# A change to a kernel

A Trainium2 kernel in raw Bass. Each change is traced through the code before it is run; then its result is given, and at the end why.

## The kernel

This version passes the check below. Parts that the changes do not touch are left out, as marked.

~~~python
from contextlib import ExitStack
import numpy as np
import concourse.bass as bass
from concourse import mybir
F32 = mybir.dt.float32
F32R = mybir.dt.float32r
BF16 = mybir.dt.bfloat16
U8 = mybir.dt.uint8
I32 = mybir.dt.int32
I16 = mybir.dt.int16
ALU = mybir.AluOpType
ACT = mybir.ActivationFunctionType
AX = mybir.AxisListType
P = 128
LN_EPS = 1e-5
BIG = 2.0 ** 100
FAR = 2.0 ** 17
class Step:
    def __init__(self, ctx, nc, name, by=1):
        self.sem, self.by, self.count, self.waited = ctx.enter_context(nc.semaphore(name)), by, 0, {}
    def did(self, instruction):
        instruction.then_inc(self.sem, self.by)
        self.count += self.by
def need(engine, step, count=None):
    count = step.count if count is None else count
    if count > step.waited.get(engine, 0):
        engine.wait_ge(step.sem, count)
        step.waited[engine] = count
class Queue:
    def __init__(self, engine):
        self.engine, self.kept = engine, []
    def _keep(self, call, args, kwargs):
        entry = Entry(call, args, kwargs)
        self.kept.append(entry)
        return entry
    def matmul(self, *args, **kwargs):
        return self._keep(self.engine.matmul, args, kwargs)
    def transpose(self, *args, **kwargs):
        return self._keep(self.engine.transpose, args, kwargs)
    def wait_ge(self, *args):
        return self._keep(self.engine.wait_ge, args, {})
    def write(self, masked):
        for entry in self.kept:
            kwargs = dict(entry.kwargs)
            unmasked = kwargs.pop("unmasked", {})
            if not masked:
                if unmasked is None:
                    continue
                kwargs.update(unmasked)
            instruction = entry.call(*entry.args, **kwargs)
            for sem, by in entry.raised:
                instruction.then_inc(sem, by)
class Entry:
    def __init__(self, call, args, kwargs):
        self.call, self.args, self.kwargs, self.raised = call, args, kwargs, []
    def then_inc(self, sem, by):
        self.raised.append((sem, by))
def build(nc, x, ctxT, pad, pad_c_in, mask, maskT, WqT_in, WkT_in, WvT_in, WoT_in, bo, wgT_in, W1, b1T_in, W2, b2, out):
    pe, dve, act, pool, sp = nc.tensor, nc.vector, nc.scalar, nc.gpsimd, nc.sync
    NB, L, E = x.shape
    NE, _, F = W1.shape
    D = 16
    H = E // D
    TT = L // P
    KC = E // P
    NT = NB * TT
    HALF = 4 * D
    MQ = H * HALF // P
    MF = F // P
    OQ = 4
    OS = P // OQ
    SCALE = 1.0 / float(np.sqrt(D))
    TS = 256
    TOP = 2
    REGION = NT * P + TS
    EXTRA = (TOP * NT * P - NE) // TS
    NTILE = NE + EXTRA
    MORE = NT * P // TS - 1
    assert TT == 2 and KC == 2 and H == 16 and MQ == 8
    x_d = x.rearrange("n (t p) e -> n p t e", p=P)
    c_d = ctxT.rearrange("n (k p) l -> n p k l", p=P)
    m_d = mask.rearrange("n (t p) k -> n p t k", p=P)
    mT_d = maskT.rearrange("n (t p) q -> n p t q", p=P)
    out_d = out.rearrange("n (t p) e -> p (n t) e", p=P)
    lists = nc.dram_tensor("lists", [NE * REGION, E], F32, kind="Internal").ap()
    results = nc.dram_tensor("results", [NTILE * TS, E], F32, kind="Internal").ap()
    top = ExitStack()
    with top:
        def step(name, by=1):
            return Step(top, nc, name, by)
        def sb(ctx, name, shape, dt=F32):
            return ctx.enter_context(nc.sbuf_tensor(name, shape, dt))
        ident = sb(top, "ident", [P, P])
        x2 = sb(top, "x2", [P, NT, E])
        b1T = sb(top, "b1T", [P, NE * MF])
        less = sb(top, "less", [P, NE, NE])
        base = sb(top, "base", [P, NE])
        place = sb(top, "place", [P, NT, NE])
        chosen = sb(top, "chosen", [P, NT, NE], BF16)
        weight = sb(top, "weight", [P, NT, NE])
        run = sb(top, "run", [P, NE], BF16)
        onesb = sb(top, "onesb", [P, P], BF16)
        zero = sb(top, "zero", [P, TS // P, E])
        w1_in = [sb(top, "w1_in0", [P, KC, F])]
        w2_in = [sb(top, "w2_in0", [P, MF, E])]
        A = ExitStack()
        bank = [A.enter_context(nc.psum_tensor(f"bank{i}", [P, 512], F32)) for i in range(8)]
        s1_bank, s2_bank, pv_bank = bank[0:2], bank[2:4], bank[4]
        MISC = (5, 6, 7)
        WqT = [sb(A, f"WqT{i}", [P, KC, E], F32R) for i in range(2)]
        WkT = [sb(A, f"WkT{i}", [P, KC, E], F32R) for i in range(2)]
        WvT = [sb(A, f"WvT{i}", [P, KC, E], F32R) for i in range(2)]
        WoT = [sb(A, f"WoT{i}", [P, KC, E], F32R) for i in range(2)]
        WgT = sb(A, "WgT", [P, KC, NE])
        bo_b = sb(A, "bo_b", [P, E])
        padB = sb(A, "padB", [P, NT])
        padR = sb(A, "padR", [P, NB, L], BF16)
        identb = sb(A, "identb", [P, P], BF16)
        before = sb(A, "before", [P, P], BF16)
# ... lines 120 to 128 left out
        mv = [sb(A, f"mv{i}", [P, TT, 2]) for i in range(2)]
        ve = [sb(A, f"ve{i}", [P, TT]) for i in range(2)]
        rstd = [sb(A, f"rstd{i}", [P, TT]) for i in range(2)]
# ... lines 132 to 135 left out
        Q = [sb(A, f"Q{i}", [P, MQ, L], F32R) for i in range(3)]
        K = [sb(A, f"K{i}", [P, MQ, L], F32R) for i in range(3)]
        V = [sb(A, f"V{i}", [P, TT, H, OS]) for i in range(3)]
# ... lines 139 to 158 left out
        pool_c = step("pool_c")
# ... lines 160 to 165 left out
        dve_ln, pool_ln, pool_x2 = step("dve_ln"), step("pool_ln"), step("pool_x2")
        dve_gate, act_gate = step("dve_gate"), step("act_gate")
# ... lines 168 to 173 left out
        ld_w.did(act.dma_start(pad_r[:].rearrange("p n l -> p (n l)"), pad.rearrange("(o n) l -> o (n l)", o=1)
                               .to_broadcast([P, NB * L])))
        made = {}
        def load(n):
            need(sp, dve_ln)
            need(sp, pool_ln)
            need(sp, pool_x2)
            need(sp, act_misc)
            need(sp, dve_lo)
            need(sp, act_bq)
            need(sp, dve_bk)
            ld_c[n % 2].did(sp.dma_start(cin[n % 2][:], c_d[n]))
            ld_x[n % 2].did(sp.dma_start(xin[n % 2][:], x_d[n]))
            ld_m[n % 2].did(sp.dma_start(min_[n % 2][:, 0], m_d[n]))
            ld_m[n % 2].did(sp.dma_start(min_[n % 2][:, 1], mT_d[n]))
        load(0)
        ld_masks.did(sp.dma_start(masks_in[:], mask.rearrange("n q k -> (n q k)").rearrange("(p f) -> p f", p=P)))
        load(1)
        pool_c.did(pool.memset(ident[:], 0.0))
        pool_c.did(pool.memset(half[:], -0.5))
        pool_c.did(pool.memset(nbig[:], -BIG))
        pool_c.did(pool.memset(less[:], 1.0))
        pool_c.did(pool.memset(before[:], 1.0))
        pool_c.did(pool.memset(onesb[:], 1.0))
        pool_c.did(pool.memset(run[:], 0.0))
        pool_c.did(pool.memset(zero[:], 0.0))
        for e in range(NE):
            pool_c.did(pool.memset(base[:, e:e + 1], float(e * REGION)))
        need(pool, pool_c)
        pool_c.did(pool.affine_select(out=ident[:], in_=ident[:], compare_op=ALU.not_equal, fill=1.0, base=0,
                                      pattern=[[-1, P]], channel_multiplier=1))
        pool_c.did(pool.affine_select(out=less[:], in_=less[:], compare_op=ALU.is_gt, fill=0.0, base=0,
                                      pattern=[[1, NE], [-1, NE]], channel_multiplier=0))
        pool_c.did(pool.affine_select(out=before[:], in_=before[:], compare_op=ALU.is_gt, fill=0.0, base=0,
                                      pattern=[[1, P]], channel_multiplier=-1))
        for i in range(3):
            pool_c.did(pool.memset(V[i][:, :, :, D:], 0.0))
        need(pool, pool_c)
        for i in range(3):
            pool_c.did(pool.memset(V[i][:, :, :, D:D + 1], 1.0))
        need(sp, pool_c)
        for e in range(NE):
            st_zero.did(sp.dma_start(lists[e * REGION:e * REGION + TS, :].rearrange("(t p) e -> p t e", p=P), zero[:]))
        ld_w1[0].did(sp.dma_start(w1_in[0][:], W1[0].rearrange("(k p) f -> p k f", p=P)))
        ld_w2[0].did(sp.dma_start(w2_in[0][:], W2[0].rearrange("(m p) d -> p m d", p=P)))
        need(dve, pool_c)
        i4 = ident[:].rearrange("p (a c d) -> p a c d", c=4, d=D)
        dve_c.did(dve.tensor_reduce(rows16[:], ident[:].rearrange("p (a h) -> p h a", h=D), AX.X, ALU.add))
        dve_c.did(dve.tensor_reduce(rowsm[:], i4[:, :, 0:2, :].rearrange("p a c d -> p a (c d)"), AX.XY, ALU.add))
        dve_c.did(dve.tensor_copy(identb[:], ident[:]))
        need(dve, dve_c)
# ... lines 225 to 247 left out
        def take():
            if not turns:
                turns.append(given.pop(0))
            b = turns.pop(0)
            for stage, count in readers[b]:
                need(pe, stage, count)
            return b
        def claim():
            while not turns:
                yield
            return take()
        def give(b):
            readers[b] = ((act_misc, act_misc.count), (dve_misc, dve_misc.count))
            given.append(b)
        def parts(src, hi, lo):
            act_misc.did(act.activation(hi, src, ACT.Copy))
            need(dve, act_misc)
            dve_misc.did(dve.tensor_tensor(lo, src, hi.bitcast(F32), ALU.subtract))
# ... lines 266 to 272 left out
        need(pe, dve_misc)
        dve_misc.did(dve.tensor_scalar(padB[:], pad_c[:], BIG, None, ALU.mult))
        dve_misc.did(dve.tensor_scalar(padR[:], pad_r[:], BIG, -2.0 * BIG, ALU.mult, ALU.add))
        weights_done = dve_misc.count
        first.close()
        for engine in (act, dve, pool):
# ... lines 279 to 284 left out
        flat = [[sb(A, f"flat{w}{i}", [P, KC, L], F32R) for i in range(2)] for w in range(2)]
        nmax = [sb(A, f"nmax{i}", [P, H, TT]) for i in range(2)]
        mrep = sb(A, "mrep", [P, TT, 2, 4, H])
        mT = [sb(A, f"mT{i}", [P, L], F32R) for i in range(2)]
        prob = [sb(A, f"prob{i}", [P, TT, L]) for i in range(3)]
        OT = [[sb(A, f"OT{i}{q}", [P, L]) for q in range(H // OQ)] for i in range(2)]
        rden = sb(A, "rden", [P, H])
        ao = sb(A, "ao", [P, TT, E])
        aT = [sb(A, f"aT{i}", [P, KC, L], F32R) for i in range(2)]
        x2n = [sb(A, f"x2n{i}", [P, TT, E]) for i in range(2)]
        yT = sb(A, "yT", [P, KC, L])
        lg = sb(A, "lg", [P, TT, NE])
        mx = sb(A, "mx", [P, TT])
        sm = sb(A, "sm", [P, TT])
        gate = sb(A, "gate", [P, TT, NE])
        larger = sb(A, "larger", [P, TT, NE, NE])
        equal = sb(A, "equal", [P, TT, NE, NE])
        rank = sb(A, "rank", [P, TT, NE])
        off = sb(A, "off", [P, TT, NE])
        ends = sb(A, "ends", [P, 2, TT])
        rows = [sb(A, f"rows{i}", [P, 2, TT], I32) for i in range(2)]
        pool_c.did(pool.memset(mrep[:], 0.0))
        def wait_made(tag):
            while tag not in made:
                yield
            for stage, count in made[tag]:
                need(pe, stage, count)
        read = {}
        def turn_rows(source, src, tag, dst):
            while source not in made:
                yield
# ... lines 316 to 335 left out
        def split_ctx(n):
            need(act, ld_c[n % 2])
            need(act, pe_misc, read.get(("c", n - 1), 0))
            act_misc.did(act.activation(cT[0][:], cin[n % 2][:], ACT.Copy))
            need(dve, ld_c[n % 2])
            need(dve, act_misc)
            dve_lo.did(dve.tensor_tensor(cT[1][:], cin[n % 2][:], cT[0][:].bitcast(F32), ALU.subtract))
            here = ((act_misc, act_misc.count), (dve_lo, dve_lo.count))
            yield
            made["c", n] = here
        def product(o, lhs, rhs):
            terms = [(lhs[a], rhs[c], kc) for kc in range(KC) for a, c in ((0, 0), (0, 1), (1, 0))]
            for j, (l, r, kc) in enumerate(terms):
                i = pe.matmul(o, l(kc), r(kc), start=(j == 0), stop=(j == len(terms) - 1))
            return i
        def norm(n, which, src, dst, last_read):
            need(dve, pool_ln)
            for t in range(TT):
                dve_ln.did(dve.bn_stats(stats[which][:, t], src[:, t]))
            yield
            need(dve, dve_ln)
            for t in range(TT):
                dve_ln.did(dve.bn_aggr(mv[which][:, t], stats[which][:, t]))
            need(pool, dve_ln)
            pool_ln.did(pool.tensor_scalar(ve[which][:], mv[which][:, :, 1], LN_EPS, None, ALU.add))
            need(pool, pool_ln)
            pool_ln.did(pool.tensor_tensor(rstd[which][:], ve[which][:], half[:], ALU.pow))
            here = pool_ln.count
            yield
            yield
            need(dve, pool_ln, here)
            need(dve, pe_misc, read.get(last_read, 0))
            for t in range(TT):
                dve_ln.did(dve.tensor_scalar(dst[:, t], src[:, t], mv[which][:, t, 0:1], rstd[which][:, t:t + 1],
                                             ALU.subtract, ALU.mult))
            here = ((dve_ln, dve_ln.count),)
            yield
            made[("xn", "x2n")[which], n] = here
        def norm1(n):
            need(dve, ld_x[n % 2])
            need(pool, ld_x[n % 2])
            need(pool, ld_w)
            for t in range(TT):
                pool_x2.did(pool.tensor_tensor(x2[:, n * TT + t], xin[n % 2][:, t], bo_b[:], ALU.add))
            yield from norm(n, 0, xin[n % 2], xn, ("xn", n - 1))
        def masks(n):
            need(act, ld_m[n % 2])
            need(act, dve_misc, weights_done)
            need(act, pe_s1, max(n - 2, 0) * H)
            for t in range(TT):
                act_bq.did(act.activation(Bq[n % 3][:, t], min_[n % 2][:, 0, t], ACT.Identity, bias=nbig[:],
# ... lines 387 to 389 left out
            need(dve, ld_m[n % 2])
            need(dve, pe_s2, max(n - 2, 0) * H)
            dve_bk.did(dve.scalar_tensor_tensor(
                Bk[n % 3][:], min_[n % 2][:, 1], BIG, padR[:, n:n + 1].to_broadcast([P, TT, L]), ALU.mult, ALU.add))
            yield
            need(dve, act_bq, here)
# ... lines 396 to 404 left out
            dve_misc.did(dve.tensor_tensor(nanb[:, n * TT:(n + 1) * TT], free_[:], free_[:], ALU.subtract))
        def project(n, which, w, src):
            tag = (("x", "c")[which], n)
            while tag not in made:
# ... lines 409 to 424 left out
            made[("q", "k")[which], n] = here
        def heads_rows(n, which, pick, m0, dst):
            tag = (("q", "k")[which], n)
            while tag not in made:
# ... lines 429 to 485 left out
        def head(g):
            n, h = divmod(g, H)
            return n, h, slice((h % 2) * HALF, (h % 2 + 1) * HALF), h // 2
        def scores_for_max(g):
            n, h, r, m = head(g)
            b = s1_bank[g % 2]
            for stage, count in ready[n]:
                need(pe, stage, count)
            need(pe, dve_max, max(g - 1, 0))
            pe.matmul(b[:], identb[:], Bq[n % 3][:].rearrange("p t l -> p (t l)"), start=True, stop=False,
                      unmasked=None)
            for t in range(TT):
                i = pe.matmul(b[:, t * L:(t + 1) * L], Q[n % 3][r, m, t * P:(t + 1) * P], K[n % 3][r, m, :],
                              start=False, stop=(t == TT - 1), unmasked=dict(start=True, stop=True))
            pe_s1.did(i)
        def take_max(g):
            n, h, _, _ = head(g)
            need(dve, pe_s1, g + 1)
            if h == 0:
                need(dve, dve_misc)
            dve_max.did(dve.tensor_reduce(nmax[n % 2][:, h, :], s1_bank[g % 2][:].rearrange("p (t k) -> p t k", t=TT),
                                          AX.X, ALU.max, negate=True))
# ... lines 508 to 522 left out
        def exponentials(g):
            need(act, pe_s2, g + 1)
            need(act, pe_pv, max(g - 2, 0))
            act_exp.did(act.activation(prob[g % 3][:].rearrange("p t l -> p (t l)"), s2_bank[g % 2][:], ACT.Exp,
                                       scale=SCALE))
# ... lines 528 to 540 left out
        def copy_out(g):
            n, h, _, _ = head(g)
            need(dve, pe_pv, g + 1)
            need(dve, pe_misc, read.get(("OT", n - 2), 0))
            dve_ot.did(dve.tensor_copy(OT[n % 2][h // OQ][:], pv_bank[:, 0:L]))
# ... lines 546 to 592 left out
        def route(n):
# ... lines 594 to 607 left out
            def over(v):
                return v.rearrange("p (t o) -> p t o", o=1).to_broadcast([P, TT, NE])
# ... lines 610 to 640 left out
            T = slice(n * TT, (n + 1) * TT)
# ... lines 642 to 655 left out
            need(dve, dve_gate)
            dve_gate.did(dve.tensor_tensor(weight[:, T], chosen[:, T], lg[:], ALU.mult))
            yield
            need(dve, pe_misc, here)
            dve_misc.did(dve.tensor_tensor(place[:, T], bank[b][:, 0:TT * NE].rearrange("p (t e) -> p t e", e=NE),
                                           base[:].rearrange("p (o e) -> p o e", o=1).to_broadcast([P, TT, NE]),
                                           ALU.add))
            give(b)
            for t in range(TT):
                need(dve, dve_gate)
                dve_gate.did(dve.tensor_tensor(run[:], run[:], chosen[:, n * TT + t], ALU.add))
            yield
            need(dve, dve_misc)
            dve_gate.did(dve.scalar_tensor_tensor(off[:], chosen[:, T], -FAR, place[:, T], ALU.mult, ALU.add))
            need(dve, dve_gate)
            dve_gate.did(dve.tensor_reduce(ends[:, 0], off[:], AX.X, ALU.min))
            need(dve, dve_gate)
            dve_gate.did(dve.tensor_tensor(off[:], chosen[:, T], place[:, T], ALU.mult))
            need(dve, dve_gate)
            dve_gate.did(dve.tensor_reduce(ends[:, 1], off[:], AX.X, ALU.max))
            need(dve, dve_gate)
            need(dve, st_list[n % 2])
            dve_gate.did(dve.tensor_scalar(rows[n % 2][:, 0], ends[:, 0], FAR, None, ALU.add))
            dve_gate.did(dve.tensor_copy(rows[n % 2][:, 1], ends[:, 1]))
            yield
            yield
            need(pool, dve_gate)
            need(pool, dve_ln)
            need(pool, st_zero)
            for t in range(TT):
                for k in range(TOP):
                    if t or k:
                        yield
                    st_list[n % 2].did(pool.indirect_dma_start(
                        out=lists, out_offset=bass.IndirectOffsetOnAxis(ap=rows[n % 2][:, k, t:t + 1], axis=0),
                        in_=x2n[n % 2][:, t], in_offset=None))
        LAG2, LAGV = 19, 20
        starts = {}
        def at(g, piece):
            starts.setdefault(g, []).append(piece)
        for n in range(NB):
            g0 = (n - 1) * H
# ... lines 698 to 718 left out
        NG = NB * H
        going = []
        for g in range(min(starts), max(starts) + 2 * H):
# ... lines 722 to 736 left out
            for piece in starts.get(g, []):
                p = piece()
                if next(p, "end") != "end":
                    going.append(p)
        assert not going
        with nc.tensor.If(hidden_keys):
# ... lines 743 to 747 left out
        for engine in (sp, act, dve, pe, pool):
            for stage in (act_bq, dve_bk, dve_lo, pe_misc, dve_misc, act_misc, pe_pv, pe_s2, act_exp, dve_ln, dve_gate, dve_ot, pool_ln,
                          pool_x2):
                need(engine, stage)
        w1_in.append(sb(top, "w1_in1", [P, KC, F]))
        w2_in.append(sb(top, "w2_in1", [P, MF, E]))
        W1p = [[sb(top, f"W1p{i}{q}", [P, KC, F], F32R) for q in range(2)] for i in range(2)]
        W2p = [[sb(top, f"W2p{i}{q}", [P, MF, E], F32R) for q in range(2)] for i in range(2)]
        b2_in = [sb(top, f"b2_in{i}", [P, E]) for i in range(4)]
        b1c = [sb(top, f"b1c{i}", [P, MF]) for i in range(3)]
        xg = [sb(top, f"xg{i}", [P, TS // P, E]) for i in range(2)]
        xgT = [[sb(top, f"xgT{i}{q}", [P, KC, TS], F32R) for q in range(2)] for i in range(2)]
        hf = [sb(top, f"hf{i}", [P, 2, TS]) for i in range(2)]
        hp = [[sb(top, f"hp{i}{q}", [P, MF, TS], F32R) for q in range(2)] for i in range(2)]
        y = [sb(top, f"y{i}", [P, TS // P, E]) for i in range(2)]
        x_bank = [top.enter_context(nc.psum_tensor("x_bank", [P, 512], F32))]
        h_bank = [top.enter_context(nc.psum_tensor(f"h_bank{i}", [P, 2, TS], F32)) for i in range(4)]
        y_bank = [top.enter_context(nc.psum_tensor(f"y_bank{i}", [P, TS // P, E], F32)) for i in range(2)]
        n_bank = top.enter_context(nc.psum_tensor("n_bank", [P, NE], F32))
        count = sb(top, "count", [P, NE])
        steps = sb(top, "steps", [P, NE, MORE])
        extra = sb(top, "extra", [P, NE])
        prod = sb(top, "prod", [P, NE, NE])
        pre = sb(top, "pre", [P, NE])
        upto = sb(top, "upto", [P, NE])
        last = sb(top, "last", [P, 1])
        number = sb(top, "number", [P, EXTRA])
        over_ = sb(top, "over_", [P, EXTRA, NE])
        past = sb(top, "past", [P, EXTRA, NE])
        tile_e = sb(top, "tile_e", [P, EXTRA])
        tile_s = sb(top, "tile_s", [P, EXTRA])
        table = sb(top, "table", [P, 2, EXTRA], I32)
        zrow = sb(top, "zrow", [P, NE], I32)
        place_ = sb(top, "place_", [P, NT, NE])
        beyond = sb(top, "beyond", [P, NT, NE])
        shift = sb(top, "shift", [P, 2, NE])
        low = sb(top, "low", [P, NT])
        is_k = sb(top, "is_k", [P, 2, NT, NE])
        picked = sb(top, "picked", [P, NT, NE])
        found = sb(top, "found", [P, 2, NT])
        gates = sb(top, "gates", [P, 2, NT])
        index = sb(top, "index", [P, 2, NT], I32)
        dve_r, pool_r, pe_r = step("dve_r"), step("pool_r"), step("pe_r")
        ld_xg = [step(f"ld_xg{i}", 16) for i in range(2)]
        ld_b2 = [step(f"ld_b2{i}", 16) for i in range(4)]
        act_w, dve_w1, dve_w2 = step("act_w"), step("dve_w1"), step("dve_w2")
        pe_xg, act_xg, dve_xg = step("pe_xg"), step("act_xg"), step("dve_xg")
        pe_h, act_h, dve_h = step("pe_h"), step("act_h"), step("dve_h")
        pe_y, dve_y = step("pe_y"), step("dve_y")
        dve_b1, act_b1, act_hi = step("dve_b1"), step("act_b1"), step("act_hi")
        st_y = step("st_y", 16)
        ld_r = [step(f"ld_r{i}", 16) for i in range(4)]
        dve_o = step("dve_o")
        st_out = step("st_out", 16)
        for k in range(MORE):
            pool_r.did(pool.memset(steps[:, :, k:k + 1], float(TS * (k + 1))))
        for k in range(EXTRA):
            pool_r.did(pool.memset(number[:, k:k + 1], float(k)))
        def tables():
            def row(v, shape):
                return v.rearrange("p (o e) -> p o e", o=1).to_broadcast(shape)
            def col(v, shape):
                return v.rearrange("p (e o) -> p e o", o=1).to_broadcast(shape)
            pe_r.did(pe.matmul(n_bank[:], onesb[:], run[:], start=True, stop=True))
            need(dve, pe_r)
# ... lines 813 to 815 left out
            need(dve, dve_r)
            dve_r.did(dve.tensor_tensor(zrow[:], count[:], base[:], ALU.add))
            yield
            need(dve, dve_r)
            dve_r.did(dve.tensor_tensor(steps[:], col(count[:], [P, NE, MORE]), steps[:], ALU.is_gt))
            yield
            need(dve, dve_r)
            dve_r.did(dve.tensor_reduce(extra[:], steps[:], AX.X, ALU.add))
            yield
            need(dve, dve_r)
# ... lines 826 to 840 left out
            full = [P, EXTRA, NE]
            dve_r.did(dve.tensor_tensor(over_[:], row(upto[:], full), col(number[:], full), ALU.is_le))
            yield
            need(dve, dve_r)
            dve_r.did(dve.tensor_reduce(tile_e[:], over_[:], AX.X, ALU.add))
            yield
            need(dve, dve_r)
            dve_r.did(dve.tensor_tensor(past[:], over_[:], row(extra[:], full), ALU.mult))
            yield
            need(dve, dve_r)
            dve_r.did(dve.tensor_reduce(tile_s[:], past[:], AX.X, ALU.add))
            yield
            need(dve, dve_r)
            dve_r.did(dve.tensor_tensor(tile_s[:], number[:], tile_s[:], ALU.subtract))
            yield
            need(dve, dve_r)
            dve_r.did(dve.tensor_scalar(tile_s[:], tile_s[:], 1.0, float(TS), ALU.add, ALU.mult))
            yield
            need(dve, dve_r)
            dve_r.did(dve.scalar_tensor_tensor(table[:, 0], tile_e[:], float(REGION), tile_s[:], ALU.mult, ALU.add))
            yield
            need(dve, dve_r)
            dve_r.did(dve.tensor_copy(table[:, 1], tile_e[:]))
            yield
            need(dve, dve_r)
            table_done.append(dve_r.count)
            bt = base[:].rearrange("p (o e) -> p o e", o=1).to_broadcast([P, NT, NE])
            dve_r.did(dve.tensor_tensor(place_[:], place[:], bt, ALU.subtract))
            yield
            need(dve, dve_r)
            dve_r.did(dve.tensor_scalar(shift[:, 0], base[:], TS / REGION, None, ALU.mult))
            yield
            need(dve, dve_r)
            dve_r.did(dve.tensor_scalar(shift[:, 1], pre[:], float(TS), float((NE - 1) * TS), ALU.mult, ALU.add))
            yield
            need(dve, dve_r)
            dve_r.did(dve.tensor_tensor(shift[:, 1], shift[:, 1], shift[:, 0], ALU.subtract))
            yield
            need(dve, dve_r)
            dve_r.did(dve.tensor_scalar(beyond[:], place_[:], float(TS), None, ALU.is_ge))
            yield
            need(dve, dve_r)
            wide = [P, NT, NE]
            dve_r.did(dve.tensor_tensor(beyond[:], beyond[:], row(shift[:, 1], wide), ALU.mult))
            yield
            need(dve, dve_r)
            dve_r.did(dve.tensor_tensor(place_[:], place_[:], row(shift[:, 0], wide), ALU.add))
            yield
            need(dve, dve_r)
            dve_r.did(dve.tensor_tensor(place_[:], place_[:], beyond[:], ALU.add))
            yield
            need(dve, dve_r)
            dve_r.did(dve.scalar_tensor_tensor(beyond[:], chosen[:], -FAR, place[:], ALU.mult, ALU.add))
            yield
            need(dve, dve_r)
            dve_r.did(dve.tensor_reduce(low[:], beyond[:], AX.X, ALU.min))
            yield
            need(dve, dve_r)
            dve_r.did(dve.tensor_tensor(is_k[:, 0], beyond[:], col(low[:], wide), ALU.is_equal))
            yield
            need(dve, dve_r)
            dve_r.did(dve.tensor_tensor(is_k[:, 1], chosen[:], is_k[:, 0], ALU.subtract))
            yield
            need(dve, dve_r)
            for k in range(TOP):
                dve_r.did(dve.tensor_tensor(picked[:], is_k[:, k], place_[:], ALU.mult))
                yield
                need(dve, dve_r)
                dve_r.did(dve.tensor_reduce(found[:, k], picked[:], AX.X, ALU.add))
                yield
                need(dve, dve_r)
                dve_r.did(dve.tensor_copy(index[:, k], found[:, k]))
                yield
                need(dve, dve_r)
                dve_r.did(dve.tensor_tensor(picked[:], is_k[:, k], weight[:], ALU.mult))
                yield
                need(dve, dve_r)
                dve_r.did(dve.tensor_reduce(gates[:, k], picked[:], AX.X, ALU.add))
                yield
                need(dve, dve_r)
        W1_d = W1.rearrange("e (k p) f -> e p k f", p=P)
        W2_d = W2.rearrange("e (m p) d -> e p m d", p=P)
        b2_d = b2.rearrange("(o e) d -> o e d", o=1)
        where = {}
        def load_weights(i):
            k = i % 2
            if i < NE:
                w1, w2, bb = W1_d[i], W2_d[i], b2_d[:, i, :]
            else:
                e = where[i][1]
                w1, w2 = (w[bass.ds(e, 1)].rearrange("o p a b -> (o p) a b") for w in (W1_d, W2_d))
                bb = b2_d[:, bass.ds(e, 1), :].rearrange("o u d -> o (u d)")
            if i > 1:
                need(sp, dve_w1, 2 * (i - 1))
            ld_w1[k].did(sp.dma_start(w1_in[k][:], w1))
            if i > 1:
                need(sp, dve_w2, 2 * (i - 1))
            ld_w2[k].did(sp.dma_start(w2_in[k][:], w2))
            need(sp, dve_y)
            ld_b2[i % 4].did(sp.dma_start(b2_in[i % 4][:], bb.to_broadcast([P, E])))
        def load_rows(i):
            k = i % 2
            if i >= NE:
                need(sp, dve_r, table_done[0])
                where[i] = (sp.value_load(table[0:1, 0, i - NE:i - NE + 1], min_val=0, max_val=NE * REGION - TS),
                            sp.value_load(table[0:1, 1, i - NE:i - NE + 1], min_val=0, max_val=NE - 1))
            if i == 0:
                need(sp, st_list[0])
                need(sp, st_list[1])
                need(sp, st_zero)
                ld_b2[0].did(sp.dma_start(b2_in[0][:], b2_d[:, 0, :].to_broadcast([P, E])))
            if i == NE:
                need(sp, ld_xg[0])
                need(sp, ld_xg[1])
                for e in range(NE):
                    z = sp.value_load(zrow[0:1, e:e + 1], min_val=e * REGION, max_val=e * REGION + REGION - TS)
                    st_zero.did(sp.dma_start(lists[bass.ds(z, TS), :].rearrange("(t p) e -> p t e", p=P), zero[:]))
                need(sp, st_zero)
            rows_ = lists[i * REGION:i * REGION + TS, :] if i < NE else lists[bass.ds(where[i][0], TS), :]
            need(sp, pe_xg)
            ld_xg[k].did(sp.dma_start(xg[k][:], rows_.rearrange("(t p) e -> p t e", p=P)))
        def split(i, which, part):
            src, dst, ld, stage, reader = ((w1_in, W1p, ld_w1, dve_w1, pe_h), (w2_in, W2p, ld_w2, dve_w2, pe_y))[which]
            k = i % 2
            n = src[k].shape[1] // 2
            c = slice(part * n, (part + 1) * n)
            read_ = (MF // 2, 1)[which] * max(i - 1, 0)
            need(act, ld[k])
            need(act, reader, read_)
            act_w.did(act.activation(dst[k][0][:, c], src[k][:, c], ACT.Copy))
            yield
            need(dve, ld[k])
            need(dve, reader, read_)
            need(dve, act_w)
            stage.did(dve.tensor_tensor(dst[k][1][:, c], src[k][:, c], dst[k][0][:, c].bitcast(F32), ALU.subtract))
        def turn_tile(i):
            k = i % 2
            need(pe, ld_xg[k])
            need(pe, dve_xg)
            for kc in range(KC):
                for t in range(TS // P):
                    ins = pe.transpose(x_bank[0][:, kc * TS + t * P:kc * TS + (t + 1) * P],
                                       xg[k][:, t, kc * P:(kc + 1) * P], ident[:])
            pe_xg.did(ins)
            need(act, pe_xg)
            need(act, pe_h)
            v = x_bank[0][:].rearrange("p (k l) -> p k l", k=KC)
            act_xg.did(act.activation(xgT[k][0][:], v, ACT.Copy))
            need(dve, act_xg)
            dve_xg.did(dve.tensor_tensor(xgT[k][1][:], v, xgT[k][0][:].bitcast(F32), ALU.subtract))
        def bias1(i):
            if i < NE:
                return b1T[:, i * MF:(i + 1) * MF]
            e = dve.value_load(table[0:1, 1, i - NE:i - NE + 1], min_val=0, max_val=NE - 1)
            need(dve, act_h, (i - 2) * MF)
            need(dve, act_b1)
            dve_b1.did(dve.tensor_copy(b1c[i % 3][:], b1T[:, bass.ds(e * MF, MF)]))
            return b1c[i % 3][:]
        def hidden(i, pair):
            k = i % 2
            b = h_bank[pair]
            need(pe, act_h, max(act_h.count - 6, 0))
            if pair == 0:
                need(pe, dve_w1)
# ... lines 1005 to 1012 left out
        def gelu(i, pair, bias):
            need(act, pe_h, i * (MF // 2) + pair + 1)
            need(act, dve_h, max(dve_h.count - 1, 0))
            need(act, act_hi, max(act_hi.count - 1, 0))
            need(act, dve_b1, max(i - NE + 1, 0))
            for u in range(2):
                m = 2 * pair + u
                act_h.did(act.activation(hf[pair % 2][:, u], h_bank[pair][:, u], ACT.Gelu, bias=bias[:, m:m + 1]))
        def hidden_parts(i, pair):
            k = i % 2
            c = slice(2 * pair, 2 * pair + 2)
            need(act, act_h)
            need(act, pe_y)
            act_hi.did(act.activation(hp[k][0][:, c], hf[pair % 2][:], ACT.Copy))
            need(dve, act_hi)
            dve_h.did(dve.tensor_tensor(hp[k][1][:, c], hf[pair % 2][:], hp[k][0][:, c].bitcast(F32), ALU.subtract))
        def outputs(i, t):
            k = i % 2
            need(pe, dve_h, h_done[i])
            need(pe, dve_w2, 2 * (i + 1))
            need(pe, dve_y)
            terms = [(m, a, c) for m in range(MF) for a, c in ((0, 0), (0, 1), (1, 0))]
            for j, (m, a, c) in enumerate(terms):
                ins = pe.matmul(y_bank[k][:, t, :], hp[k][a][:, m, t * P:(t + 1) * P], W2p[k][c][:, m, :],
                                start=(j == 0), stop=(j == len(terms) - 1))
            if t == TS // P - 1:
                pe_y.did(ins)
        def store(i):
            k = i % 2
            need(dve, pe_y, i + 1)
            need(dve, ld_b2[i % 4])
            need(dve, st_y)
            for t in range(TS // P):
                dve_y.did(dve.tensor_tensor(y[k][:, t], y_bank[k][:, t], b2_in[i % 4][:], ALU.add))
            need(sp, dve_y)
            st_y.did(sp.dma_start(results[i * TS:(i + 1) * TS, :].rearrange("(t p) e -> p t e", p=P), y[k][:]))
        h_done = {}
        table_done = []
        load_weights(1)
        load_rows(0)
        load_rows(1)
        for j, which in ((0, 0), (0, 1), (1, 0)):
            for part in range(2):
                for _ in split(j, which, part):
                    pass
        need(act, pe_misc)
# ... lines 1059 to 1061 left out
        next_bias = bias1(0)
        for i in range(NTILE + 1):
            if i < NTILE:
                bias, next_bias = next_bias, None
                for pair in range(MF // 2):
                    hidden(i, pair)
                    gelu(i, pair, bias)
                    which, j = (0, i + 1) if pair < 2 else (1, i)
                    s = split(j, which, pair % 2) if 0 < i and j < NTILE else iter(())
                    hidden_parts(i, pair)
                    next(s, None)
                    next(s, None)
                    for _ in range(2):
                        next(working, None)
                    if pair == 1 and i + 1 < NTILE:
                        turn_tile(i + 1)
                        next_bias = bias1(i + 1)
                    if pair == 2 and i + 2 < NTILE:
                        load_rows(i + 2)
                    if pair == 3 and i + 2 < NTILE:
                        load_weights(i + 2)
                h_done[i] = dve_h.count
            if i:
                for t in range(TS // P):
                    outputs(i - 1, t)
                store(i - 1)
        got = [[sb(top, f"got{k}{j}", [P, E]) for j in range(4)] for k in range(TOP)]
        need(pool, st_y)
        need(pool, dve_r)
        def gather(T):
            need(pool, dve_o)
            for k in range(TOP):
                ld_r[T % 4].did(pool.indirect_dma_start(
                    out=got[k][T % 4][:], out_offset=None, in_=results,
                    in_offset=bass.IndirectOffsetOnAxis(ap=index[:, k, T:T + 1], axis=0)))
        for T in range(3):
            gather(T)
        for T in range(NT):
            if T + 3 < NT:
                gather(T + 3)
            need(dve, ld_r[T % 4])
            for k in range(TOP):
                need(dve, dve_o)
                dve_o.did(dve.scalar_tensor_tensor(x2[:, T], got[k][T % 4][:], gates[:, k, T:T + 1], x2[:, T],
                                                   ALU.mult, ALU.add))
            if T % 4 == 3:
                need(sp, dve_o)
                st_out.did(sp.dma_start(out_d[:, T - 3:T + 1], x2[:, T - 3:T + 1]))
        need(sp, st_out)
def kernel(x, ctx_1024, mask_BxS2_bf1, mask_BxSxS2_bf1, L0_xattn_Wq, L0_xattn_Wk, L0_xattn_Wv, L0_xattn_Wo,
           L0_xattn_bo, L0_ffn_w_gate, L0_ffn_W1, L0_ffn_b1, L0_ffn_W2, L0_ffn_b2):
    import concourse.bacc as bacc
    from concourse.bass_utils import run_bass_kernel_spmd
    tokens, p = mask_BxS2_bf1.size, P
    named = dict(x=x, ctxT=ctx_1024.transpose(0, 2, 1), pad=mask_BxS2_bf1,
                 pad_c_in=mask_BxS2_bf1.reshape(tokens // p, p).T, mask=mask_BxSxS2_bf1,
                 maskT=mask_BxSxS2_bf1.transpose(0, 2, 1), WqT_in=L0_xattn_Wq.T, WkT_in=L0_xattn_Wk.T,
                 WvT_in=L0_xattn_Wv.T, WoT_in=L0_xattn_Wo.T, bo=L0_xattn_bo, wgT_in=L0_ffn_w_gate.T, W1=L0_ffn_W1,
                 b1T_in=L0_ffn_b1.reshape(-1, p).T, W2=L0_ffn_W2, b2=L0_ffn_b2)
    nc = bacc.Bacc("TRN2", target_bir_lowering=False, num_devices=1)
    arrays, args = {}, {}
    for name, a in named.items():
        a = np.ascontiguousarray(a)
        if a.dtype == bool:
            a = a.view(np.uint8)
        arrays[f"in_{name}"] = a
        args[name] = nc.dram_tensor(f"in_{name}", a.shape, mybir.dt.from_np(a.dtype), kind="ExternalInput").ap()
    out = nc.dram_tensor("out_0", np.shape(x), F32, kind="ExternalOutput").ap()
    build(nc, out=out, **args)
    r = run_bass_kernel_spmd(nc, [arrays], core_ids=[0])
    return r.results[0]["out_0"]
~~~

## The check

Each version is built for the chip and then run in the instruction-level simulator with its race detector on. The run must end, and the outputs must be finite and agree with the reference within bounds. A version can fail by a data race, a semaphore race, a deadlock, NaN or inf, wrong values, a read of memory that it has not written, or a refusal by the build. The simulator fills memory that was never written with NaN and refuses most reads of bytes that still belong to an earlier tile.

## Change 1, to the kernel above

~~~diff
--- before.py
+++ after.py
@@ -82,8 +82,10 @@
     m_d = mask.rearrange("n (t p) k -> n p t k", p=P)
     mT_d = maskT.rearrange("n (t p) q -> n p t q", p=P)
     out_d = out.rearrange("n (t p) e -> p (n t) e", p=P)
-    lists = nc.dram_tensor("lists", [NE * REGION, E], F32, kind="Internal").ap()
-    results = nc.dram_tensor("results", [NTILE * TS, E], F32, kind="Internal").ap()
+    W = E + 2
+    NONE = 2.0 ** 20
+    lists = nc.dram_tensor("lists", [NE * REGION, W], F32, kind="Internal").ap()
+    results = nc.dram_tensor("results", [TOP * NT * P + 1, E], F32, kind="Internal").ap()
     top = ExitStack()
     with top:
         def step(name, by=1):
@@ -100,7 +102,8 @@
         weight = sb(top, "weight", [P, NT, NE])
         run = sb(top, "run", [P, NE], BF16)
         onesb = sb(top, "onesb", [P, P], BF16)
-        zero = sb(top, "zero", [P, TS // P, E])
+        zero = sb(top, "zero", [P, TS // P, W])
+        ids = sb(top, "ids", [P, NT], I32)
         w1_in = [sb(top, "w1_in0", [P, KC, F])]
         w2_in = [sb(top, "w2_in0", [P, MF, E])]
         A = ExitStack()
@@ -196,7 +199,9 @@
         pool_c.did(pool.memset(before[:], 1.0))
         pool_c.did(pool.memset(onesb[:], 1.0))
         pool_c.did(pool.memset(run[:], 0.0))
-        pool_c.did(pool.memset(zero[:], 0.0))
+        pool_c.did(pool.memset(zero[:, :, 0:E + 1], 0.0))
+        pool_c.did(pool.memset(zero[:, :, E + 1:W], NONE))
+        pool_c.did(pool.iota(ids[:], pattern=[[TOP * P, NT]], base=1, channel_multiplier=TOP))
         for e in range(NE):
             pool_c.did(pool.memset(base[:, e:e + 1], float(e * REGION)))
         need(pool, pool_c)
@@ -291,7 +296,7 @@
         rden = sb(A, "rden", [P, H])
         ao = sb(A, "ao", [P, TT, E])
         aT = [sb(A, f"aT{i}", [P, KC, L], F32R) for i in range(2)]
-        x2n = [sb(A, f"x2n{i}", [P, TT, E]) for i in range(2)]
+        x2n = [sb(A, f"x2n{i}", [P, TT, W]) for i in range(2)]
         yT = sb(A, "yT", [P, KC, L])
         lg = sb(A, "lg", [P, TT, NE])
         mx = sb(A, "mx", [P, TT])
@@ -366,7 +371,7 @@
             need(dve, pool_ln, here)
             need(dve, pe_misc, read.get(last_read, 0))
             for t in range(TT):
-                dve_ln.did(dve.tensor_scalar(dst[:, t], src[:, t], mv[which][:, t, 0:1], rstd[which][:, t:t + 1],
+                dve_ln.did(dve.tensor_scalar(dst[:, t, 0:E], src[:, t], mv[which][:, t, 0:1], rstd[which][:, t:t + 1],
                                              ALU.subtract, ALU.mult))
             here = ((dve_ln, dve_ln.count),)
             yield
@@ -674,6 +679,11 @@
             need(dve, dve_gate)
             dve_gate.did(dve.tensor_reduce(ends[:, 1], off[:], AX.X, ALU.max))
             need(dve, dve_gate)
+            dve_gate.did(dve.tensor_copy(x2n[n % 2][:, :, E], ids[:, T]))
+            dve_gate.did(dve.tensor_tensor(off[:], chosen[:, T], base[:].rearrange("p (o e) -> p o e", o=1)
+                                           .to_broadcast([P, TT, NE]), ALU.mult))
+            need(dve, dve_gate)
+            dve_gate.did(dve.tensor_reduce(x2n[n % 2][:, :, E + 1], off[:], AX.X, ALU.add))
             need(dve, st_list[n % 2])
             dve_gate.did(dve.tensor_scalar(rows[n % 2][:, 0], ends[:, 0], FAR, None, ALU.add))
             dve_gate.did(dve.tensor_copy(rows[n % 2][:, 1], ends[:, 1]))
@@ -755,7 +765,8 @@
         W2p = [[sb(top, f"W2p{i}{q}", [P, MF, E], F32R) for q in range(2)] for i in range(2)]
         b2_in = [sb(top, f"b2_in{i}", [P, E]) for i in range(4)]
         b1c = [sb(top, f"b1c{i}", [P, MF]) for i in range(3)]
-        xg = [sb(top, f"xg{i}", [P, TS // P, E]) for i in range(2)]
+        xg = [sb(top, f"xg{i}", [P, TS // P, W]) for i in range(2)]
+        slot = [sb(top, f"slot{i}", [P, TS // P], I32) for i in range(4)]
         xgT = [[sb(top, f"xgT{i}{q}", [P, KC, TS], F32R) for q in range(2)] for i in range(2)]
         hf = [sb(top, f"hf{i}", [P, 2, TS]) for i in range(2)]
         hp = [[sb(top, f"hp{i}{q}", [P, MF, TS], F32R) for q in range(2)] for i in range(2)]
@@ -776,17 +787,14 @@
         past = sb(top, "past", [P, EXTRA, NE])
         tile_e = sb(top, "tile_e", [P, EXTRA])
         tile_s = sb(top, "tile_s", [P, EXTRA])
+        twice = sb(top, "twice", [P, EXTRA])
         table = sb(top, "table", [P, 2, EXTRA], I32)
         zrow = sb(top, "zrow", [P, NE], I32)
-        place_ = sb(top, "place_", [P, NT, NE])
         beyond = sb(top, "beyond", [P, NT, NE])
-        shift = sb(top, "shift", [P, 2, NE])
         low = sb(top, "low", [P, NT])
         is_k = sb(top, "is_k", [P, 2, NT, NE])
         picked = sb(top, "picked", [P, NT, NE])
-        found = sb(top, "found", [P, 2, NT])
         gates = sb(top, "gates", [P, 2, NT])
-        index = sb(top, "index", [P, 2, NT], I32)
         dve_r, pool_r, pe_r = step("dve_r"), step("pool_r"), step("pe_r")
         ld_xg = [step(f"ld_xg{i}", 16) for i in range(2)]
         ld_b2 = [step(f"ld_b2{i}", 16) for i in range(4)]
@@ -795,7 +803,8 @@
         pe_h, act_h, dve_h = step("pe_h"), step("act_h"), step("dve_h")
         pe_y, dve_y = step("pe_y"), step("dve_y")
         dve_b1, act_b1, act_hi = step("dve_b1"), step("act_b1"), step("act_hi")
-        st_y = step("st_y", 16)
+        st_y = [step(f"st_y{i}", 16) for i in range(4)]
+        dve_slot = step("dve_slot")
         ld_r = [step(f"ld_r{i}", 16) for i in range(4)]
         dve_o = step("dve_o")
         st_out = step("st_out", 16)
@@ -863,33 +872,11 @@
             dve_r.did(dve.tensor_copy(table[:, 1], tile_e[:]))
             yield
             need(dve, dve_r)
+            dve_r.did(dve.tensor_scalar(twice[:], tile_e[:], 2.0 * REGION, None, ALU.mult))
+            yield
+            need(dve, dve_r)
             table_done.append(dve_r.count)
-            bt = base[:].rearrange("p (o e) -> p o e", o=1).to_broadcast([P, NT, NE])
-            dve_r.did(dve.tensor_tensor(place_[:], place[:], bt, ALU.subtract))
-            yield
-            need(dve, dve_r)
-            dve_r.did(dve.tensor_scalar(shift[:, 0], base[:], TS / REGION, None, ALU.mult))
-            yield
-            need(dve, dve_r)
-            dve_r.did(dve.tensor_scalar(shift[:, 1], pre[:], float(TS), float((NE - 1) * TS), ALU.mult, ALU.add))
-            yield
-            need(dve, dve_r)
-            dve_r.did(dve.tensor_tensor(shift[:, 1], shift[:, 1], shift[:, 0], ALU.subtract))
-            yield
-            need(dve, dve_r)
-            dve_r.did(dve.tensor_scalar(beyond[:], place_[:], float(TS), None, ALU.is_ge))
-            yield
-            need(dve, dve_r)
             wide = [P, NT, NE]
-            dve_r.did(dve.tensor_tensor(beyond[:], beyond[:], row(shift[:, 1], wide), ALU.mult))
-            yield
-            need(dve, dve_r)
-            dve_r.did(dve.tensor_tensor(place_[:], place_[:], row(shift[:, 0], wide), ALU.add))
-            yield
-            need(dve, dve_r)
-            dve_r.did(dve.tensor_tensor(place_[:], place_[:], beyond[:], ALU.add))
-            yield
-            need(dve, dve_r)
             dve_r.did(dve.scalar_tensor_tensor(beyond[:], chosen[:], -FAR, place[:], ALU.mult, ALU.add))
             yield
             need(dve, dve_r)
@@ -903,15 +890,6 @@
             yield
             need(dve, dve_r)
             for k in range(TOP):
-                dve_r.did(dve.tensor_tensor(picked[:], is_k[:, k], place_[:], ALU.mult))
-                yield
-                need(dve, dve_r)
-                dve_r.did(dve.tensor_reduce(found[:, k], picked[:], AX.X, ALU.add))
-                yield
-                need(dve, dve_r)
-                dve_r.did(dve.tensor_copy(index[:, k], found[:, k]))
-                yield
-                need(dve, dve_r)
                 dve_r.did(dve.tensor_tensor(picked[:], is_k[:, k], weight[:], ALU.mult))
                 yield
                 need(dve, dve_r)
@@ -958,6 +936,7 @@
                 need(sp, st_zero)
             rows_ = lists[i * REGION:i * REGION + TS, :] if i < NE else lists[bass.ds(where[i][0], TS), :]
             need(sp, pe_xg)
+            need(sp, dve_slot)
             ld_xg[k].did(sp.dma_start(xg[k][:], rows_.rearrange("(t p) e -> p t e", p=P)))
         def split(i, which, part):
             src, dst, ld, stage, reader = ((w1_in, W1p, ld_w1, dve_w1, pe_h), (w2_in, W2p, ld_w2, dve_w2, pe_y))[which]
@@ -982,6 +961,11 @@
                     ins = pe.transpose(x_bank[0][:, kc * TS + t * P:kc * TS + (t + 1) * P],
                                        xg[k][:, t, kc * P:(kc + 1) * P], ident[:])
             pe_xg.did(ins)
+            own = 2.0 * REGION * i if i < NE else twice[:, i - NE:i - NE + 1]
+            need(dve, ld_xg[k])
+            need(dve, st_y[i % 4])
+            dve_slot.did(dve.scalar_tensor_tensor(slot[i % 4][:], xg[k][:, :, E + 1], own, xg[k][:, :, E],
+                                                  ALU.is_lt, ALU.add))
             need(act, pe_xg)
             need(act, pe_h)
             v = x_bank[0][:].rearrange("p (k l) -> p k l", k=KC)
@@ -1041,11 +1025,15 @@
             k = i % 2
             need(dve, pe_y, i + 1)
             need(dve, ld_b2[i % 4])
-            need(dve, st_y)
+            need(dve, st_y[(i - 2) % 4])
             for t in range(TS // P):
                 dve_y.did(dve.tensor_tensor(y[k][:, t], y_bank[k][:, t], b2_in[i % 4][:], ALU.add))
-            need(sp, dve_y)
-            st_y.did(sp.dma_start(results[i * TS:(i + 1) * TS, :].rearrange("(t p) e -> p t e", p=P), y[k][:]))
+            need(pool, dve_y)
+            need(pool, dve_slot)
+            for t in range(TS // P):
+                st_y[i % 4].did(pool.indirect_dma_start(
+                    out=results, out_offset=bass.IndirectOffsetOnAxis(ap=slot[i % 4][:, t:t + 1], axis=0),
+                    in_=y[k][:, t], in_offset=None))
         h_done = {}
         table_done = []
         load_weights(1)
@@ -1085,28 +1073,29 @@
                 for t in range(TS // P):
                     outputs(i - 1, t)
                 store(i - 1)
-        got = [[sb(top, f"got{k}{j}", [P, E]) for j in range(4)] for k in range(TOP)]
-        need(pool, st_y)
-        need(pool, dve_r)
-        def gather(T):
-            need(pool, dve_o)
+        GT = 4
+        got = [sb(top, f"got{i}", [P, GT, TOP, E]) for i in range(3)]
+        r_d = results[1:1 + TOP * NT * P, :].rearrange("(t p k) e -> p t k e", p=P, k=TOP)
+        need(dve, dve_r)
+        for stage in st_y:
+            need(sp, stage)
+        def fetch(G):
+            need(sp, dve_o)
+            ld_r[G % 3].did(sp.dma_start(got[G % 3][:], r_d[:, G * GT:(G + 1) * GT]))
+        for G in range(3):
+            fetch(G)
+        for G in range(NT // GT):
+            need(dve, ld_r[G % 3])
             for k in range(TOP):
-                ld_r[T % 4].did(pool.indirect_dma_start(
-                    out=got[k][T % 4][:], out_offset=None, in_=results,
-                    in_offset=bass.IndirectOffsetOnAxis(ap=index[:, k, T:T + 1], axis=0)))
-        for T in range(3):
-            gather(T)
-        for T in range(NT):
-            if T + 3 < NT:
-                gather(T + 3)
-            need(dve, ld_r[T % 4])
-            for k in range(TOP):
-                need(dve, dve_o)
-                dve_o.did(dve.scalar_tensor_tensor(x2[:, T], got[k][T % 4][:], gates[:, k, T:T + 1], x2[:, T],
-                                                   ALU.mult, ALU.add))
-            if T % 4 == 3:
-                need(sp, dve_o)
-                st_out.did(sp.dma_start(out_d[:, T - 3:T + 1], x2[:, T - 3:T + 1]))
+                for t in range(GT):
+                    T = G * GT + t
+                    need(dve, dve_o, max(dve_o.count - GT + 1, 0))
+                    dve_o.did(dve.scalar_tensor_tensor(x2[:, T], got[G % 3][:, t, k], gates[:, k, T:T + 1], x2[:, T],
+                                                       ALU.mult, ALU.add))
+            if G + 3 < NT // GT:
+                fetch(G + 3)
+            need(act, dve_o)
+            st_out.did(act.dma_start(out_d[:, G * GT:(G + 1) * GT], x2[:, G * GT:(G + 1) * GT]))
         need(sp, st_out)
 def kernel(x, ctx_1024, mask_BxS2_bf1, mask_BxSxS2_bf1, L0_xattn_Wq, L0_xattn_Wk, L0_xattn_Wv, L0_xattn_Wo,
            L0_xattn_bo, L0_ffn_w_gate, L0_ffn_W1, L0_ffn_b1, L0_ffn_W2, L0_ffn_b2):
~~~

### Trace

1. The diff in order.
 - `lists` widens to W=E+2=258 columns. `results` becomes TOP\*NT\*P+1 rows.
 - `zero` widens and `ids` is new. The memset of `zero` splits in two, and an iota fills `ids`.
 - `x2n` widens, and `norm` writes `0:E`.
 - `route` writes columns E and E+1 of `x2n`, the latter through `off`.
 - `xg` widens. `slot`, `twice`, four `st_y` semaphores and `dve_slot` are new. `place_`, `shift`, `found` and `index` go, with their yields.
 - `load_rows` waits on `dve_slot`. `turn_tile` computes `slot`, and `store` scatters from Pool.
 - The tail reads `results` by plain SP DMA into `got[3]`, combines, and stores from ACT.

2. Setup. `zero[:, :, 0:256+1]` is 0 and column 257 is 2^20; together they cover the tile. Both raise `pool_c`, and `need(sp, pool_c)` precedes the first `st_zero` DMA. `ids[p,T] = 1 + 256T + 2p`, int32, raises `pool_c`; DVE passes `need(dve, pool_c)` long before `route`. The largest slot is 1+256(NT-1)+254+1 = 256NT, the last row of `results`.

3. Tags. Does the slot formula give each pair its own row? A token with experts a<b stores (a+b)\*REGION. Tile of expert e tests `sum < 2*REGION*e`: for e=a it is false (row id), for e=b true (id+1). So k=0 is the lower expert. `is_k[:,0]` picks the minimum of `place - FAR` among chosen, again the lower expert, so `gates[:,k]` matches. All values are small integers, exact in fp32. A zero row gives id 0 and 2^20 < own false while 2\*REGION\*(NE-1) < 2^20; place must stay below FAR=2^17 for the existing `ends` arithmetic, so twice it stays below 2^18. Its slot is row 0.

4. Writes to `x2n` columns E and E+1 stand before `need(dve, st_list[n % 2])`. Can they hit the scatter of batch n-2, which now reads those columns? `norm(n,1,...)` rewrites columns 0:E of the same buffer, both t, on the DVE queue earlier. That write would itself race with all four scatters of n-2 unless DVE had waited for them by then; the ordering wait is in omitted lines of `output`/`route`. Given the starting kernel is race-free, the later DVE writes inherit it. The scatters of batch n pass `need(pool, dve_gate)` after the new increments, so they see both columns.

5. `off` reuse: the reduce to `ends[:,1]` is followed by `need(dve, dve_gate)`, then the `chosen*base` write, another wait, and the reduce. The copy of `ids` touches another column. The operands are a BF16 and an FP32 SBUF tensor, with an FP32 output; DVE allows that.

6. `norm` for `xn`: `dst[:, t, 0:E]` is the whole row, as before. `turn_rows` readers of `x2n` are left out.

7. Tables. `twice` follows a wait after `tile_e`, and the wait after it precedes `table_done.append`. Its first reader is `turn_tile(NE)` on DVE, emitted at i=NE-1, after `load_rows(NE)` at i=NE-2 has already needed `table_done[0]`. One more yield precedes the append, against eight `next` calls per tile; part of `tables` is left out, so the margin is not computed exactly. The removed readers of `place_`, `shift` and `found` are all removed; `pre` stays. `gates` is covered by the new `need(dve, dve_r)`.

8. `turn_tile`: `slot[i%4]` waits for `ld_xg[k]` and for `st_y[i%4]`, whose count holds store(i-4). Scalar `own` is an immediate or a [P,1] fp32 pointer. `xg[k]` is overwritten after `need(sp, pe_xg)` and `need(sp, dve_slot)`: at `load_rows(i+2)`, slot(i) is already counted. Closed.

9. `store(i)`: `y[k]` was read by store(i-2), waited through `st_y[(i-2)%4]`; for i=0,1 that count is 0. Values: store(0) brings `st_y[0]` to 32. Store(4) raises it only after Pool waits `dve_slot`, which follows DVE's wait for 32, so no increment mixes. Deadlock: at iteration i, Pool waits slot(i+1), which waits store(i-3), already issued and independent of store(i-1). No cycle.

10. Row 0. Padding rows all scatter to row 0, inside one DMA and between unordered DMAs. The Trainium skill's DMA page says that with repeated destinations one writer's data lands. Nothing reads row 0: `r_d` starts at 1. Values are safe. Whether unordered writes to a row nobody reads count as a race in the detector is not settled by the printed lines. Unused extra tiles may repeat an earlier tile (lines left out); they would rewrite equal values, with the same open question.

11. Tail. SP waits all four `st_y` at final counts, and every row 1..256NT has one owner. `fetch(G+3)` waits `dve_o` after group G's reads, and DVE waited `ld_r[G%3]` before that, so the semaphore is clean. `need(dve, dve_o, count-3)`: at k=1, t=0 of group 0, count is 4, so the wait is for 1, exactly the k=0 write of the same T. In group 1, the distance is again 4. ACT waits `dve_o` before storing `x2`; `need(sp, st_out)` ends it.

12. Space. MF=8 from four pairs and four banks, so F=1024. Per-partition bytes in the last phase:
 - `ident` 512, `onesb` 256, `zero` 2064, both input weights 32768.
 - `W1p`/`W2p` 65536, `b2_in` 4096, `b1c` 96, `xg` 4128, `slot` 32.
 - `xgT` 8192, `hf` 4096, `hp` 32768, `y` 4096, `got` 24576.

 The sum is 183216. `x2` adds 1024\*NT. With NT=16 it is 199600, leaving about 13,200 below about 212,800. Small tables with NE=8 take about 6 KiB, and with NE=16 about 12 KiB, so both fit. With NT=32 it is 215984, too much. NT is not printed; the three initial fetches need NT≥12. This stays the main uncertainty along with row 0.

13. Weighing. Slots, counters and waits agree everywhere traced. The riskiest new access is the scatter to `results` through `slot`, closed by `need(pool, dve_slot)` and by `own` separating the two experts; the sink row is never read. The remaining doubts are SBUF room for `got` if the batch is large, and the detector's view of row 0. The forecast is that the version passes.

Verdict before the run: it passes the check (chance of passing: 66 in 100).

### Result

The version failed with a data race.

~~~text
RaceCondition: Single-core race (core 0)
WRITE(results) without proper synchronization with prior op WRITE(results) that updates st_y1 to 80, but this WRITE only waited on st_y1 >= 64. Both are SDMA packets (numbered per (queue, engine) ring, over the whole run, in the order their producers registered them): prior is packets on SWDGE queue 0 (qPoolDynamic) engines 7,8,9,10,11,12,13,14,15 (#50 on engine 0); current is packets on SWDGE queue 0 (qPoolDynamic) engines 0,1,2,3,4,5,6,7,8,9,10,11,12,13,14,15 (#51 on engine 0): the two DMAs spray these bytes over their engines differently (or the simulator does not know which engine moves wh [cut]
Prior Instruction I-10036 :  PL DMACopy out=[dt.float32@results_set:[[256, 4097], [1, 256]]] in=[dt.float32@y1_set:[[512, 128], [1, 256]], dt.int32@slot1_set:[[2, 128], [1, 1]], R[Pool_last_index_10034]] queue=qPoolDynamic mode=Copy oob_is_err=True cce_op=AluOpType.bypass single_packet=False ant_dge_precooked=False  update:S[st_y1]+=16
Current Instruction I-10039 :  PL DMACopy out=[dt.float32@results_set:[[256, 4097], [1, 256]]] in=[dt.float32@y1_set+256:[[512, 128], [1, 256]], dt.int32@slot1_set+1:[[2, 128], [1, 1]], R[Pool_last_index_10037]] queue=qPoolDynamic mode=Copy oob_is_err=True cce_op=AluOpType.bypass single_packet=False ant_dge_precooked=False  update:S[st_y1]+=16
~~~

## Trying a fix

Step 10 located this and left it open. The prior scatter, `t=0` of `store(9)`, raises `st_y1` to 80; the current one, `t=1`, knows only 64, after `store(5)`. Padding likely gives both row 0. Likely repeated tiles share rows too, so each scatter must follow its predecessor's completion.

~~~diff
--- before.py
+++ after.py
@@ -1031,5 +1031,7 @@
             need(pool, dve_y)
             need(pool, dve_slot)
+            need(pool, st_y[(i - 1) % 4])
             for t in range(TS // P):
+                need(pool, st_y[i % 4])
                 st_y[i % 4].did(pool.indirect_dma_start(
                     out=results, out_offset=bass.IndirectOffsetOnAxis(ap=slot[i % 4][:, t:t + 1], axis=0),
~~~

Pool now waits for both scatters of `store(i - 1)` before `t=0`, and for `t=0` before `t=1`, so all writes to `results` form one chain. Each wait names the full count of DMAs already issued, so it adds neither a deadlock nor an uncounted increment. Space is unchanged. Duplicates of row 0 inside one DMA remain, but are never read. The main risk is that the detector objects to them, or that the tail hides another fault. Chance of passing: 85 in 100.

The patched version passed the check.

The run confirms that the two added waits remove the reported race and bring no deadlock; the patched version was not run on a chip. It does not show which row was shared, and the repeated tiles are a guess at left-out lines. The patch cures the fault and gives up overlap between scatters, disjoint ones included. "all writes to `results` form one chain" is false inside one scatter: its duplicates of row 0 stay unordered.

## Why change 1 failed

The deciding rule is the race check's: two Pool DMAs that write the same bytes need a completion wait or an explicit Pool drain between them, even on one queue. The Trainium skill's page on DMA agrees that a queue does not order two DMAs. Before the change the stores went to disjoint rows, `results[i * TS:(i + 1) * TS, :]`.

By the code a chip's output should not suffer from row 0, because `r_d` starts at row 1. This was not run on a chip.

The trace in hindsight. Step 10 reached the place and then left it open: "Whether unordered writes to a row nobody reads count as a race in the detector is not settled by the printed lines." Step 13 then forecast a pass. The check lists a data race as a failure separate from wrong values, so harmless values could not close the question. Step 13 also called the scatter closed by `need(pool, dve_slot)` and `own`; that wait covers the making of `slot` and does not order a scatter after the one issued just before it, and `own` separates real pairs, not the padding rows.

Step 9 stands. Each of its waits counts both scatters of a store, so the two may share a semaphore; that does not order their writes to `results`.

Step 12's sum of 183216 recounts correctly. The 4097 rows of `results` give NT = 16, hence 199600 bytes, and the version was built and ran, so the space doubt falls away. Step 10's second question, unused extra tiles repeating real rows, rests on omitted lines; the patched version's waits order such writes as well.

To carry over. When a change turns disjoint stores into indirect scatters with a shared sink row, check for a completion wait between every two scatters that can name that row. That nobody reads the row protects the output, but it does not satisfy a race check.
